# A change to a kernel

A Trainium2 kernel in Tile for eight cores. Each change is traced through the code before it is run; then its result is given, and at the end why.

## The inputs

From the reference program:

~~~python
kernel_name = 'mk_vit_tower_d1_tok_img1024_r4_d5178e'
~~~

The reference program's inputs, by name, type and shape, before any split over the cores:

~~~text
x: bfloat16 [4, 512, 256, 4]
L0_tok_weight: bfloat16 [256, 4]
L0_tok_weighted_sum: bfloat16 [256, 256]
L0_attn_qkv_w: bfloat16 [768, 256]
L0_attn_qkv_b: bfloat16 [768]
L0_attn_rpb: bfloat16 [16, 25]
L0_attn_proj_w: bfloat16 [256, 256]
L0_attn_proj_b: bfloat16 [256]
L0_ffn_controller: bfloat16 [256, 32, 4]
L0_ffn_f1: bfloat16 [256, 32, 4, 32]
L0_ffn_bias: bfloat16 [32, 4, 32]
L0_ffn_f2: bfloat16 [32, 4, 32, 256]
~~~

## The kernel

This version passes the check below.

~~~python
import numpy as np
import ml_dtypes
import concourse.bass as bass
from concourse import mybir
from concourse.libnrt import PhysicalAddress, get_dma_mask_from_physical, logical_to_physical_core_id
BF = mybir.dt.bfloat16
F32 = mybir.dt.float32
ACT = mybir.ActivationFunctionType
ALU = mybir.AluOpType
AX = mybir.AxisListType
NEG = -30000.0
def input_shard_spec():
    return {"x": (("core_a", "core_b"), None, None, None)}
def _f(ap, dims):
    return bass.AP(ap.tensor, ap.offset, [list(ap.ap[0])] + [list(d) for d in dims])
def _consts():
    bf = ml_dtypes.bfloat16
    p = np.arange(128)
    ident = np.eye(128, dtype=np.float32)
    flip = np.zeros((128, 128), np.float32)
    flip[p, (p // 32) * 32 + 31 - p % 32] = 1
    sumw = (p[:, None] // 32 == np.arange(64)[None, :] // 16).astype(np.float32)
    hm = ((p[:, None] // 16) % 4 == np.arange(128)[None, :] // 32).astype(np.float32)
    ca = np.concatenate([ident, flip, sumw, hm], axis=1).astype(bf)
    esel = np.zeros((128, 8, 128), np.float32)
    for s in range(8):
        for q in range(128):
            esel[16 * s + 4 * (q // 32) + q % 4, s, q] = 1
    gmask = ((p % 32) // 4)[:, None] == np.arange(256)[None, :] // 32
    tie = np.tile(np.linspace(0.0, 1e-6, 32).astype(np.float32), 8)
    hi = tie.astype(bf).astype(np.float32)
    tl = np.zeros((128, 128), np.float32)
    tr = np.zeros((128, 256), np.float32)
    tl[0:2] = 1
    tr[0] = hi
    tr[1] = tie - hi
    fbc = np.zeros((128, 128), np.float32)
    oneh = np.zeros((128, 32, 8, 4), np.float32)
    for t in range(32):
        oneh[t, t] = 1
    for e in range(4):
        fbc[32 + e] = np.where(p // 32 == e, 0.0, -1e30)
        oneh[32 + e, :, :, e] = 1
    cb = np.concatenate([esel.reshape(128, 1024), gmask, tl, tr, oneh.reshape(128, 1024)], axis=1).astype(bf)
    m = np.zeros((2, 128, 3, 44), np.float32)
    q = 31 - p % 32
    kk = np.arange(44)
    inter = (kk[None, :] >= q[:, None]) & (kk[None, :] <= q[:, None] + 12)
    k0 = kk - 6
    ni = np.maximum(q - 6, 0)
    start = (k0[None, :] >= ni[:, None]) & (k0[None, :] <= ni[:, None] + 12)
    k1 = 480 - 6 + kk
    ni = np.minimum(480 + q - 6, 512 - 13)
    end = (k1[None, :] >= ni[:, None]) & (k1[None, :] <= ni[:, None] + 12)
    for half in range(2):
        vs = [inter if half else start, inter, end if half else inter]
        for v in range(3):
            m[half, :, v] = np.where(vs[v], 0.0, NEG)
    return ca, cb, m.reshape(256, 132).astype(bf), fbc.astype(bf)
def kernel(tc, ins, outs):
    nc = tc.nc
    ins = {k: v[:] for k, v in ins.items()}
    out = outs[0][:]
    ca_np, cb_np, msk_np, fbc_np = _consts()
    ca_d = nc.inline_tensor(ca_np, name="ca_d")
    cb_d = nc.inline_tensor(cb_np, name="cb_d")
    msk_d = nc.inline_tensor(msk_np, name="msk_d")
    fbc_d = nc.inline_tensor(fbc_np, name="fbc_d")
    zero_d = nc.inline_tensor(np.zeros((1, 150), ml_dtypes.bfloat16), name="zero_d")
    pad_d = nc.dram_tensor("rpbpad", (1, 550), BF)
    with (
        tc.sbuf_pool(name="sb", bufs=1) as sb,
        tc.psum_pool(name="ph", bufs=1) as php,
        tc.psum_pool(name="ps", bufs=6) as psw,
    ):
        def T(shape, name, dt=BF, **k):
            return sb.tile(shape, dt, name=name, **k)
        def ps(shape, dt=F32):
            return psw.tile(shape, dt, name="w", tag="w")
        x2 = ins["x"].rearrange("b h i d -> (b h) (i d)")
        xo = [T([128, 1024], f"xo{t}") for t in range(2)]
        xh = T([32, 1024], "xh")
        ws = T([128, 2, 256], "ws")
        w4 = T([128, 2, 4], "w4")
        ca = T([128, 448], "ca")
        cb = T([128, 2688], "cb")
        msk = T([128, 132], "msk")
        qkvw = T([128, 6, 256], "qkvw")
        qkvb = T([128, 768], "qkvb")
        pjw = T([128, 2, 256], "pjw")
        pjb = T([128, 256], "pjb")
        ctl = T([128, 2, 128], "ctl")
        f1 = [T([128, 4096], f"f1_{t}") for t in range(2)]
        f2 = [T([128, 16, 256], f"f2_{t}") for t in range(2)]
        fbx = T([128, 128], "fbx")
        bias0 = T([128, 4, 44], "bias0")
        ones = T([128, 288], "ones")
        junk = T([128, 512], "junk")
        eps = T([128, 1], "eps", F32)
        ve = [T([128, 5, 4, 4, 16], f"ve{t}") for t in range(2)]
        pz = [[T([128, 8, 64], f"pz{t}{r}") for r in range(2)] for t in range(2)]
        every = [T([128, 7, 256], f"every{t}") for t in range(2)]
        def warm(n, cols=512, wk=None):
            wk = wk or ps([128, 512])
            for _ in range(n):
                nc.tensor.matmul(wk[:, 0:cols], lhsT=junk[:, 0:128], rhs=junk[:, 0:cols], start=True, stop=True)
        with tc.manual_schedule(engines={mybir.EngineType.PE, mybir.EngineType.Activation, mybir.EngineType.DVE, mybir.EngineType.Pool, mybir.EngineType.SP}):
            nc.vector.memset(junk[:], 0.0)
            nc.scalar.preload_act_table_set("natural_log_exp_and_others")
            nc.sync.dma_start(out=ca[:], in_=ca_d[:, :])
            nc.scalar.dma_start(out=w4[:], in_=ins["L0_tok_weight"].rearrange("(t p) d -> p t d", p=128))
            nc.scalar.dma_start(out=ws[:], in_=ins["L0_tok_weighted_sum"].rearrange("(t p) i -> p t i", p=128))
            nc.gpsimd.dma_start(out=pad_d[:, 75:475], in_=ins["L0_attn_rpb"].rearrange("h k -> (h k)").rearrange("(o k) -> o k", o=1))
            nc.gpsimd.dma_start(out=_f(pad_d[:, 0:1], [[475, 2], [1, 75]]), in_=_f(zero_d[:, 0:1], [[75, 2], [1, 75]]))
            pid = nc.sync.partition_id()
            half = nc.sync.snap(pid % 2)
            for t in range(2):
                nc.sync.dma_start(out=xo[t][:], in_=x2[bass.ds(half * 256 + t * 128, 128), :])
            nc.scalar.dma_start(out=xh[:], in_=x2[240:272, :])
            nc.sync.dma_start(out=qkvw[:], in_=ins["L0_attn_qkv_w"].rearrange("(t p) c -> p t c", p=128))
            nc.sync.dma_start(out=msk[:], in_=msk_d[bass.ds(half * 128, 128), :])
            for hp in range(4):
                nc.sync.dma_start(out=bias0[32 * hp:32 * hp + 32, :, :],
                                  in_=bass.AP(pad_d[:, :].tensor, hp * 25 + 50, [[1, 32], [100, 4], [1, 44]]))
            nc.sync.dma_start(out=pjw[:], in_=ins["L0_attn_proj_w"].rearrange("(t p) c -> p t c", p=128))
            nc.sync.dma_start(out=ctl[:], in_=ins["L0_ffn_controller"].rearrange("(t p) e s -> p t (e s)", p=128))
            nc.sync.dma_start(out=cb[:], in_=cb_d[:, :])
            nc.sync.dma_start(out=fbx[32:128, :], in_=fbc_d[32:128, :])
            nc.sync.dma_start(out=fbx[0:32, :], in_=ins["L0_ffn_bias"].rearrange("e s f -> (e s f)").rearrange("(t q) -> t q", q=128))
            f1d = ins["L0_ffn_f1"].rearrange("(t p) e s f -> p t (e s f)", p=128)
            f2d = ins["L0_ffn_f2"].rearrange("e s f d -> (e s f) d").rearrange("(t p) d -> p t d", p=128)
            for t in range(2):
                nc.sync.dma_start(out=f1[t][:], in_=f1d[:, t, :])
            for t in range(2):
                nc.sync.dma_start(out=f2[t][:], in_=f2d[:, 16 * t:16 * t + 16, :])
            warm(7)
            nc.vector.memset(eps[:], 1e-5)
            nc.vector.memset(ones[:], 0.0)
            nc.vector.memset(qkvb[:], 0.0)
            nc.vector.memset(pjb[:], 0.0)
            nc.vector.memset(ones[0:1, :], 1.0)
            nc.gpsimd.dma_start(out=qkvb[0:1, :], in_=ins["L0_attn_qkv_b"].rearrange("(o c) -> o c", o=1))
            nc.gpsimd.dma_start(out=pjb[0:1, :], in_=ins["L0_attn_proj_b"].rearrange("(o c) -> o c", o=1))
            for t in range(2):
                for r in range(2):
                    nc.gpsimd.memset(pz[t][r][:], 0.0)
            for t in range(2):
                nc.gpsimd.memset(ve[t][:], 0.0)
            bt = T([128, 2, 3, 2, 44], "bt")
            for r in range(2):
                for hf in range(2):
                    nc.gpsimd.tensor_tensor(out=bt[:, r, :, hf, :], in0=_f(bias0[:, 2 * hf + r, :], [[0, 3], [1, 44]]),
                                            in1=msk[:].rearrange("p (v k) -> p v k", v=3), op=ALU.add)
            ident = ca[:, 0:128]
            flip = ca[:, 128:256]
            sumw = ca[:, 256:320]
            esel = cb[:, 0:1024]
            gmask = cb[:, 1024:1280]
            tl = cb[:, 1280:1408]
            tr = cb[:, 1408:1664]
            oneh = cb[:, 1664:2688]
            def act(o, i, func=ACT.Copy, **k):
                nc.scalar.activation(out=o, in_=i, func=func, **k)
            def acopy(o, i):
                nc.scalar.copy(out=o, in_=i)
            def vcopy(o, i):
                nc.vector.tensor_copy(out=o, in_=i)
            h = [php.tile([128, 512], F32, name=f"h{t}") for t in range(2)]
            ht = [h[t][:, 0:256] for t in range(2)]
            w4f = T([128, 2, 4], "w4f", F32)
            wt = [T([128, 4, 256], f"wt{ih}") for ih in range(2)]
            xt = [T([128, 8, 128], f"xt{t}") for t in range(2)]
            xth = T([128, 8, 32], "xth")
            hn = [T([128, 256], f"hn{t}") for t in range(2)]
            hnh = T([32, 256], "hnh")
            qkvt = T([128, 2, 768], "qkvt")
            pjt = T([128, 2, 256], "pjt")
            hnt = T([128, 2, 256], "hnt")
            hnth = T([128, 2, 64], "hnth")
            kt = T([128, 2, 288], "kt")
            qe = [T([128, 2, 4, 4, 32], f"qe{t}") for t in range(2)]
            xn = [T([128, 256], f"xn{t}") for t in range(2)]
            xnt = [T([128, 2, 128], f"xnt{t}") for t in range(2)]
            pmT = T([128, 256], "pmT")
            pm = [T([128, 128], f"pm{t}") for t in range(2)]
            dt_ = T([128, 2, 8, 2, 64], "dt_")
            pe = [T([128, 8, 128], f"pe{t}") for t in range(2)]
            fo = [T([128, 256], f"fo{t}") for t in range(2)]
            it = [T([128, 8, 32], f"it{k}") for k in range(4)]
            inter = [T([128, 2, 256], f"inter{k}") for k in range(4)]
            def mm(o, l, r, start, stop, **k):
                nc.tensor.matmul(o, lhsT=l, rhs=r, start=start, stop=stop, skip_group_check=True, **k)
            def vmul(o, i, sc):
                nc.vector.tensor_scalar(out=o, in0=i, scalar1=sc, scalar2=None, op0=ALU.mult)
            def vrelu(o, i):
                nc.vector.tensor_scalar(out=o, in0=i, scalar1=0.0, scalar2=None, op0=ALU.max)
            def ln_stats(src, np_):
                st = sb.tile([np_, 6], F32, name="st", bufs=4)
                nc.vector.bn_stats(out=st[:], in_=src)
                return st
            def ln_aggr(st, np_):
                mvv = sb.tile([np_, 2], F32, name="mvv", bufs=4)
                nc.vector.bn_aggr(out=mvv[:], in_=st[:])
                return mvv
            def ln_rstd(mvv, np_):
                rs = sb.tile([np_, 2], F32, name="rs", bufs=4)
                act(rs[:, 0:1], mvv[:, 1:2], ACT.Ln, bias=eps[0:np_, :])
                act(rs[:, 1:2], rs[:, 0:1], ACT.Exp, scale=-0.5)
                return rs
            def ln_norm(dst, src, mvv, rs):
                nc.vector.tensor_scalar(out=dst, in0=src, scalar1=mvv[:, 0:1], scalar2=rs[:, 1:2], op0=ALU.subtract, op1=ALU.mult)
            def proj_bias(t):
                mm(ht[t], ones[:, 0:128], pjb[:], False, False)
            def chunk(src, c):
                ih, d = divmod(c, 4)
                return _f(src[:, 512 * ih + d:512 * ih + d + 1], [[4, 128]])
            def tok(dst, xt_):
                for c in range(8):
                    mm(dst, xt_[:, c, :], wt[c // 4][:, c % 4, :], c == 0, c == 7)
            def xtrans(t, cg):
                pt = ps([128, 4, 128], BF)
                for c in range(4):
                    nc.tensor.transpose(out=pt[:, c, :], in_=chunk(xo[t][:], 4 * cg + c), identity=ident)
                (acopy if t and not cg else vcopy)(xt[t][:, 4 * cg:4 * cg + 4, :], pt[:])
            vcopy(w4f[:], w4[:])
            dgs = [T([128, 4, 128], f"dg{oh}") for oh in range(2)]
            for oh in range(2):
                for d in range(4):
                    vmul(dgs[oh][:, d, :], ident, w4f[:, oh, d:d + 1])
            def wprod(oh, ih):
                pw = ps([128, 4, 128])
                mm(pw[:].rearrange("p a b -> p (a b)"), ws[:, oh, 128 * ih:128 * ih + 128], dgs[oh][:].rearrange("p a b -> p (a b)"), True, True)
                (vcopy if (oh, ih) == (0, 1) else acopy)(wt[ih][:, :, 128 * oh:128 * oh + 128], pw[:])
            for oh in range(2):
                for ih in range(2):
                    wprod(oh, ih)
            def hn_t(t):
                pt = ps([128, 2, 128], BF)
                for ch in range(2):
                    nc.tensor.transpose(out=pt[:, ch, :], in_=hn[t][:, 128 * ch:128 * ch + 128], identity=ident)
                (vcopy if t else acopy)(hnt[:, :, 128 * t:128 * t + 128], pt[:])
            qss = [T([128, 2, 128], f"qs{t}") for t in range(2)]
            def qproj(t):
                pq = ps([128, 2, 128])
                for hf in range(2):
                    for ch in range(2):
                        mm(pq[:, hf, :], qkvt[:, ch, 128 * hf:128 * hf + 128], hnt[:, ch, 128 * t:128 * t + 128], ch == 0, False)
                    mm(pq[:, hf, :], qkvb[:, 128 * hf:128 * hf + 128], ones[:, 0:128], False, True)
                return pq
            def qmask(t):
                nc.vector.tensor_tensor(out=qe[t][:].rearrange("p f b h q -> p (f b) h q"), in0=_f(qss[t][:, 0, 0:1], [[32, 8], [0, 4], [1, 32]]),
                                        in1=_f(ca[:, 320:321], [[0, 8], [32, 4], [1, 32]]), op=ALU.mult)
            xtrans(0, 0)
            xtrans(0, 1)
            pt = ps([128, 8, 32], BF)
            for c in range(8):
                nc.tensor.transpose(out=pt[:, c, :], in_=chunk(xh[:], c), identity=ident[0:32, 0:32])
            acopy(xth[:], pt[:])
            xtrans(1, 0)
            xtrans(1, 1)
            def qkvw_t(ch):
                pt = ps([128, 768], BF)
                for r in range(6):
                    nc.tensor.transpose(out=pt[:, 128 * r:128 * r + 128], in_=qkvw[:, r, 128 * ch:128 * ch + 128], identity=ident)
                return pt
            def score_bias(t):
                for r in range(2):
                    score_bias1(t, r)
            def score_bias1(t, r):
                ss = ps([128, 8, 44])[:]
                if True:
                    for n, (v, b0, nb) in enumerate([(0, 0, 1), (1, 1, 3)] if t == 0 else [(1, 0, 3), (2, 3, 1)]):
                        mm(ss[:, 2 * b0:2 * (b0 + nb), :], flip, _f(bt[:, r, v], [[0, nb], [44, 2], [1, 44]]), n == 0, False)
                    sm[t, r] = [ss, None]
            sm = {}
            tok(ht[0], xt[0])
            pq0 = qkvw_t(0)
            st0 = ln_stats(ht[0], 128)
            acopy(qkvt[:, 0, 0:256], pq0[:, 0:256])
            mv0 = ln_aggr(st0, 128)
            tok(ht[1], xt[1])
            rs0 = ln_rstd(mv0, 128)
            st1 = ln_stats(ht[1], 128)
            mv1 = ln_aggr(st1, 128)
            ln_norm(hn[0][:], ht[0], mv0, rs0)
            acopy(qkvt[:, 0, 256:768], pq0[:, 256:768])
            hh = ps([32, 256])
            tok(hh[:], xth)
            rs1 = ln_rstd(mv1, 128)
            ln_norm(hn[1][:], ht[1], mv1, rs1)
            sth = ln_stats(hh[:], 32)
            hn_t(0)
            pq1 = [ps([128, 256], BF), ps([128, 512], BF)]
            for r in range(6):
                nc.tensor.transpose(out=pq1[r >= 2][:, 128 * (r - 2 * (r >= 2)):128 * (r - 2 * (r >= 2)) + 128], in_=qkvw[:, r, 128:256], identity=ident)
            vcopy(qkvt[:, 1, 0:256], pq1[0][:])
            mvh = ln_aggr(sth, 32)
            acopy(qkvt[:, 1, 256:512], pq1[1][:, 0:256])
            score_bias1(0, 0)
            hn_t(1)
            score_bias1(0, 1)
            proj_bias(0)
            proj_bias(1)
            rsh = ln_rstd(mvh, 32)
            pq = qproj(0)
            act(qss[0][:], pq[:], scale=0.25)
            ln_norm(hnh[:], hh[:], mvh, rsh)
            nc.gpsimd.tensor_copy(out=_f(hnth[:, 0, 16:17], [[64, 2], [16, 2], [1, 16]]), in_=_f(hnt[:, 0, 0:1], [[256, 2], [240, 2], [1, 16]]))
            def kproj(dst, hf, src, start):
                for ch in range(2):
                    mm(dst, qkvt[:, ch, 256 + 128 * hf:384 + 128 * hf], src(ch), start and ch == 0, ch == 1)
            def vproj(t):
                vproj_out(t, vproj_mm(t))
            def vproj_mm(t):
                j0, nj = 5 * t, 5 - t
                pv = ps([128, 5, 64])
                for j in range(nj):
                    for ch in range(2):
                        for hp in range(4):
                            jj = j0 + j
                            src = hnth[:, ch, 4 * jj:4 * jj + 32] if jj in (0, 8) else hnt[:, ch, 32 * jj - 16:32 * jj + 16]
                            mm(pv[32 * hp:32 * hp + 32, j, :], src,
                               _f(qkvt[:, ch, 512 + 16 * hp:513 + 16 * hp], [[64, 4], [1, 16]]), ch == 0, False, tile_position=(0, 32 * hp))
                    for hp in range(4):
                        mm(pv[32 * hp:32 * hp + 32, j, :], ones[:, 0:32], _f(qkvb[:, 512 + 16 * hp:513 + 16 * hp], [[64, 4], [1, 16]]),
                           False, True, tile_position=(0, 32 * hp))
                return pv
            def vproj_out(t, pv):
                nj = 5 - t
                vs = T([128, 5, 64], "vs", bufs=2)
                acopy(vs[:, 0:nj, :], pv[:, 0:nj, :])
                for hp in range(4):
                    nc.gpsimd.tensor_copy(out=ve[t][32 * hp:32 * hp + 32, 0:nj, :, hp, :],
                                          in_=vs[32 * hp:32 * hp + 32, 0:nj, :].rearrange("p j (c d) -> p j c d", d=16))
                return vs
            def scores(t, bs):
                for b in bs:
                    for hf in range(2):
                        for r in range(2):
                            bg = 4 * t + b
                            mm(sm[t, r][0][:, 2 * b + hf, :], qe[t][64 * r:64 * r + 64, hf, b].rearrange("p a q -> p (a q)"),
                               kt[64 * r:64 * r + 64, hf, 32 * bg + 10:32 * bg + 54], False, b == bs[-1] and hf == 1)
            def rowmax(t, r):
                mx = T([128, 8], "mx", BF, bufs=4)
                nc.vector.tensor_reduce(out=mx[:], in_=sm[t, r][0], axis=AX.X, op=ALU.max, negate=True)
                sm[t, r][1] = mx
            def subm(t, r):
                s, mx = sm[t, r]
                mm(s.rearrange("p a b -> p (a b)"), ident, _f(mx[:], [[1, 8], [0, 44]]), False, True)
            def probs(t, r):
                act(pz[t][r][:, :, 10:54], sm[t, r][0], ACT.Exp)
                pTr = T([128, 8, 2, 32], "pT", bufs=4)
                nc.vector.transpose(out=pTr[:].rearrange("p a b q -> p (a b q)"), in_=pz[t][r][:].rearrange("p a b -> p (a b)"))
                pT[t, r] = pTr
            def sums(t):
                psm = [ps([128, 128]) for _ in range(2)]
                for r in range(2):
                    for hf in range(2):
                        for kb in range(2):
                            mm(psm[hf][64 * r:64 * r + 64].rearrange("p (b q) -> p b q", q=32), sumw, _f(pT[t, r][:, hf, kb, 0:1], [[128, 4], [1, 32]]), kb == 0, kb == 1)
                rl = T([128, 2, 128], "rl", F32, bufs=2)
                rc = T([128, 2, 128], "rc", F32, bufs=2)
                for hf in range(2):
                    act(rl[:, hf], psm[hf][:], ACT.Ln)
                for hf in range(2):
                    act(rc[:, hf], rl[:, hf], ACT.Exp, scale=-1.0)
                return rc
            def attend_mm(t, po, b):
                for hf in range(2):
                    for kb in range(2):
                        for r in range(2):
                            jj = 4 * t + b + kb
                            mm(po[64 * r:64 * r + 64, hf, 32 * b:32 * b + 32],
                               ve[jj // 5][:, jj % 5, 2 * hf + r].rearrange("p a d -> p (a d)"),
                               pT[t, r][:, 2 * b + hf, kb, :], kb == 0, kb == 1)
            def attend_out(t, po, rc):
                ot = T([128, 2, 128], "ot", bufs=2)
                for hf in range(2):
                    nc.vector.tensor_tensor(out=ot[:, hf], in0=po[:, hf], in1=rc[:, hf], op=ALU.mult)
                return ot
            def proj(t, ot):
                for hf in range(2):
                    mm(ht[t], ot[:, hf, :], pjt[:, hf, :], False, hf == 1)
            pqq = qproj(1)
            def kmain(hf):
                pk = h[hf][:, 256:512]
                kproj(pk, hf, lambda ch: hnt[:, ch, :], False)
                return pk
            pk0 = kmain(0)
            pt = ps([128, 2, 32], BF)
            for ch in range(2):
                nc.tensor.transpose(out=pt[:, ch, :], in_=hnh[:, 128 * ch:128 * ch + 128], identity=ident[0:32, 0:32])
            pk1 = kmain(1)
            qmask(0)
            act(qss[1][:], pqq[:], scale=0.25)
            acopy(kt[:, 0, 16:272], pk0)
            acopy(_f(hnth[:, 0, 0:1], [[64, 2], [48, 2], [1, 16]]), pt[:].rearrange("p c (s k) -> p c s k", k=16))
            acopy(kt[:, 1, 16:272], pk1)
            qmask(1)
            score_bias1(1, 0)
            pkh = ps([128, 2, 32])
            for hf in range(2):
                kproj(pkh[:, hf, :], hf, lambda ch: _f(hnth[:, ch, 0:1], [[48, 2], [1, 16]]), True)
            acopy(_f(kt[:, 0, 0:1], [[288, 2], [272, 2], [1, 16]]), pkh[:].rearrange("p c (s k) -> p c s k", k=16))
            score_bias1(1, 1)
            scores(0, (1, 2, 3))
            acopy(qkvt[:, 1, 512:768], pq1[1][:, 256:512])
            scores(0, (0,))
            scores(1, (0, 1, 2, 3))
            vproj(0)
            for t, r in ((0, 0), (0, 1), (1, 0), (1, 1)):
                rowmax(t, r)
            subm(0, 0)
            subm(0, 1)
            pv1 = vproj_mm(1)
            pT = {}
            probs(0, 0)
            probs(0, 1)
            vs1 = vproj_out(1, pv1)
            subm(1, 0)
            probs(1, 0)
            subm(1, 1)
            probs(1, 1)
            pt = ps([128, 2, 256], BF)
            for ch in range(2):
                for r in range(2):
                    nc.tensor.transpose(out=pt[:, ch, 128 * r:128 * r + 128], in_=pjw[:, r, 128 * ch:128 * ch + 128], identity=ident)
            acopy(pjt[:], pt[:])
            for t in range(2):
                nc.gpsimd.memset(every[t][:], 0.0)
            warm(1, 256)
            rc0 = sums(0)
            po0 = ps([128, 2, 128])
            for b in range(3):
                attend_mm(0, po0, b)
            attend_mm(0, po0, 3)
            ot0 = attend_out(0, po0, rc0)
            for hf in range(2):
                nc.vector.memset(h[hf][:, 256:512], 0.0)
            rc1 = sums(1)
            po1 = ps([128, 2, 128])
            for b in range(4):
                attend_mm(1, po1, b)
            proj(0, ot0)
            ot1 = attend_out(1, po1, rc1)
            st0 = ln_stats(ht[0], 128)
            mv0 = ln_aggr(st0, 128)
            bfull = [T([128, 256], f"bfull{k}") for k in range(2)]
            pb = [ps([128, 256]) for _ in range(2)]
            for k in range(2):
                mm(pb[k][:], fbx[:], oneh[:, 512 + 256 * k:768 + 256 * k], True, True)
                acopy(bfull[k][:], pb[k][:])
            rs0 = ln_rstd(mv0, 128)
            proj(1, ot1)
            warm(5, 256)
            st1 = ln_stats(ht[1], 128)
            mv1 = ln_aggr(st1, 128)
            rs1 = ln_rstd(mv1, 128)
            ln_norm(xn[0][:], ht[0], mv0, rs0)
            def xn_t(t):
                pt = [ps([128, 128], BF) for _ in range(2)]
                for ch in range(2):
                    nc.tensor.transpose(out=pt[ch][:], in_=xn[t][:, 128 * ch:128 * ch + 128], identity=ident)
                for ch in range(2):
                    (vcopy if t and ch else acopy)(xnt[t][:, ch, :], pt[ch][:])
            def route_tie():
                pl = ps([128, 4, 32])
                mm(pl[:].rearrange("p g t -> p (g t)"), tl, tr[:, 0:128], True, False)
                return pl
            def route_mm(t, pl):
                for ch in range(2):
                    mm(pl[:].rearrange("p g t -> p (g t)"), ctl[:, ch, :], xnt[t][:, ch, :], False, ch == 1)
            def route_out(t, pl):
                lm = T([128, 4], "lm", F32, bufs=2)
                nc.vector.tensor_reduce(out=lm[:], in_=pl[:], axis=AX.X, op=ALU.max)
                nc.vector.tensor_tensor(out=pmT[:, 128 * t:128 * t + 128].rearrange("p (g t) -> p g t", t=32), in0=pl[:], in1=_f(lm[:], [[1, 4], [0, 32]]), op=ALU.is_equal)
            def pm_t(t):
                nc.tensor.transpose(out=pmt[t][:], in_=pmT[:, 128 * t:128 * t + 128], identity=ident)
                acopy(pm[t][:], pmt[t][:])
            pds = {}
            def dispatch(t):
                for r in range(4):
                    low = t == 1 and r >= 2
                    pds[t, r] = pd = h[r - 2][:, 256:512].rearrange("p (d e) -> p d e", d=2) if low else W[4 * t + r][:, 0:256].rearrange("p (d e) -> p d e", d=2)
                    for d in range(2):
                        mm(pd[:, d, :], xn[t][32 * r:32 * r + 32, 128 * d:128 * d + 128], pm[t][32 * r:32 * r + 32, :], not low, True, tile_position=(32 * r, 0))
            def dt_out(t, r, eng, hs=(0, 1)):
                for_all = len(hs) == 2
                o = dt_[:, :, 4 * t + r] if for_all else dt_[:, hs[0], 4 * t + r]
                i = pds[t, r].rearrange("p d (h e) -> p h d e", h=2)
                eng(o, i if for_all else i[:, hs[0]])
            place = {(0, q): (q, 1) for q in range(4)} | {(1, 0): (4, 1), (1, 1): (5, 1), (1, 2): (0, 0), (1, 3): (1, 0)}
            def pps(t, q):
                b, u = place[t, q]
                return W[b][:, 256 * u:256 * u + 256].rearrange("p (j c) -> p j c", j=2)
            def expand(t, q, js=(0, 1)):
                for j in js:
                    s8 = 2 * q + j
                    mm(pps(t, q)[:, j, :], esel[:, 128 * s8:128 * s8 + 128], pmT[:, 128 * t:128 * t + 128], True, True)
            def expand_out(t, q):
                nc.vector.tensor_tensor(out=pe[t][:, 2 * q:2 * q + 2, :], in0=pps(t, q), in1=_f(gmask[:, 128 * t:128 * t + 1], [[0, 2], [1, 128]]), op=ALU.mult)
            xn_t(0)
            ln_norm(xn[1][:], ht[1], mv1, rs1)
            pl0 = route_tie()
            pl1 = route_tie()
            warm(2, 256)
            xn_t(1)
            route_mm(0, pl0)
            wk = ps([128, 512])
            warm(1, 256, wk)
            route_out(0, pl0)
            route_mm(1, pl1)
            warm(2, 256, wk)
            pmt = [ps([128, 128], BF) for _ in range(2)]
            W = [ps([128, 512]) for _ in range(6)]
            ipos = [W_[:, 0:256] for W_ in (W[4], W[5])] + [h[hf][:, 256:512] for hf in range(2)]
            def inner_bias(k):
                if k < 2:
                    mm(ipos[k], fbx[:], oneh[:, 256 * k:256 * k + 256], True, False)
                else:
                    acopy(ipos[k], bfull[k - 2][:])
            def inner(k):
                pi = ipos[k].rearrange("p (a b) -> p a b", b=32)
                for i in range(8):
                    ti = 8 * k + i
                    for d in range(2):
                        mm(pi[:, i, :], f1[d][:, 128 * ti:128 * ti + 128], _f(dt_[:, ti // 16, 0, d, 4 * (ti % 16):4 * (ti % 16) + 1], [[128, 8], [1, 4]]), False, i == 7 and d == 1)
                act(it[k][:], pi, ACT.Relu)
            opos = [(W[0], W[0]), (W[2], W[2]), (W[1], W[1]), (W[3], W[4])]
            def outer(k):
                for k2 in range(2):
                    u = k2 if k < 3 else 0
                    for c in range(4):
                        ti = 8 * k + 4 * k2 + c
                        mm(opos[k][k2][32 * c:32 * c + 32, 256 * u:256 * u + 256], it[k][:, 4 * k2 + c, :], f2[ti // 16][:, ti % 16, :], True, True, tile_position=(0, 32 * c))
            def combine(t, k):
                for s8 in (2 * k, 2 * k + 1):
                    mm(ht[t], pe[t][:, s8, :], inter[k][:, s8 % 2, :], False, s8 == 7)
            pm_t(0)
            route_out(1, pl1)
            for q in range(3):
                expand(0, q)
            expand(0, 3, (0,))
            pm_t(1)
            expand(0, 3, (1,))
            dispatch(0)
            dispatch(1)
            expand(1, 0)
            expand(1, 1)
            dt_out(0, 0, acopy)
            dt_out(0, 1, vcopy)
            dt_out(0, 2, acopy, (0,))
            dt_out(0, 3, vcopy, (0,))
            expand(1, 2)
            expand(1, 3)
            dt_out(1, 2, acopy, (0,))
            dt_out(1, 3, vcopy, (0,))
            dt_out(1, 0, acopy)
            dt_out(1, 1, vcopy, (0,))
            dt_out(0, 2, acopy, (1,))
            dt_out(1, 1, vcopy, (1,))
            dt_out(1, 2, acopy, (1,))
            dt_out(0, 3, vcopy, (1,))
            dt_out(1, 3, acopy, (1,))
            inner_bias(0)
            inner_bias(2)
            inner_bias(3)
            inner(0)
            inner_bias(1)
            inner(1)
            for t, q in ((0, 0), (1, 2), (0, 2), (0, 1), (1, 3), (0, 3), (1, 0)):
                expand_out(t, q)
            for k in range(2, 4):
                inner(k)
            for k in range(4):
                outer(k)
            for k in range(3):
                (vcopy if k == 1 else acopy)(inter[k][:].rearrange("p j c -> p (j c)"), opos[k][0][:])
            vcopy(inter[3][:, 0], W[3][:, 0:256])
            acopy(inter[3][:, 1], W[4][:, 0:256])
            expand_out(1, 1)
            for k in range(4):
                combine(0, k)
            acopy(fo[0][:], ht[0])
            for k in range(4):
                combine(1, k)
            vcopy(fo[1][:], ht[1])
        with tc.collective(replica_groups=[list(range(8))], shared_outs=[every[0][:], every[1][:]], sems=2) as cc:
            for arm in tc.SwitchCoreId([mybir.EngineType.Pool]):
                rank = arm.logical % 8
                if rank:
                    dst = PhysicalAddress.from_phys(
                        logical_to_physical_core_id(arm.logical - rank, arm.node_id_4), node_id=arm.node_id_4)
                    for t in range(2):
                        cc.remote_dma(every[t][:, rank - 1, :], fo[t][:], remote_sem=cc.sems[t], pid=dst.pnc, routing_id=dst.rid,
                                      dma_engine_mask=get_dma_mask_from_physical(arm.pa.phys, dst.phys))
                else:
                    base = arm.logical
                    cc.wait_entry_barrier(synchronizes=[every[0][:], every[1][:]])
                    for t in range(2):
                        n = 0
                        for r in range(1, 8):
                            src = logical_to_physical_core_id(base + r, arm.node_id_4)
                            n += bin(get_dma_mask_from_physical(src, arm.pa.phys)).count("1")
                        cc.wait_inc(cc.sems[t], n, acquire=[every[t][:]])
        of = out.rearrange("b h d -> (b h) d").rearrange("(r t p) d -> p t r d", p=128, t=2)
        with tc.manual_schedule(engines={mybir.EngineType.SP}):
            for t in range(2):
                nc.sync.dma_start(out=of[:, t, 0], in_=fo[t][:])
            nc.sync.dma_start(out=of[:, 0, 1:8], in_=every[0][:])
        nc.scalar.dma_start(out=of[:, 1, 1:8], in_=every[1][:])
~~~

## The check

Each version is built for the chip and then run in the instruction-level simulator with its race detector on. The run must end, and the outputs must be finite and agree with the reference within bounds. A version can fail by a data race, a semaphore race, a deadlock, NaN or inf, wrong values, a read of memory that it has not written, or a refusal by the build. The simulator fills memory that was never written with NaN and refuses most reads of bytes that still belong to an earlier tile. Tile gives a tile its slot at its first write; tiles of one tag take their slots in the order in which the code first writes them, while other ready work may be reordered; a deadlock over slots is found when the kernel is built.

## Change 1, to the kernel above

~~~diff
--- before.py
+++ after.py
@@ -56,16 +56,32 @@
         vs = [inter if half else start, inter, end if half else inter]
         for v in range(3):
             m[half, :, v] = np.where(vs[v], 0.0, NEG)
-    return ca, cb, m.reshape(256, 132).astype(bf), fbc.astype(bf)
+    m1 = np.zeros((2, 128, 2, 28), np.float32)
+    q = 15 - p % 16
+    kk = np.arange(28)
+    inter = (kk[None, :] >= q[:, None]) & (kk[None, :] <= q[:, None] + 12)
+    k1 = 496 - 6 + kk
+    ni = np.minimum(496 + q - 6, 512 - 13)
+    end = (k1[None, :] >= ni[:, None]) & (k1[None, :] <= ni[:, None] + 12)
+    for half in range(2):
+        for v, ok in enumerate([inter, end if half else inter]):
+            m1[half, :, v] = np.where(ok, 0.0, NEG)
+    msk = np.concatenate([m.reshape(256, 132), m1.reshape(256, 56)], axis=1).astype(bf)
+    flip1 = np.zeros((128, 128), np.float32)
+    flip1[p, (p // 16) * 16 + 15 - p % 16] = 1
+    hm1 = (p[:, None] // 16 == 4 * ((p[None, :] // 16) % 2) + p[None, :] // 32).astype(np.float32)
+    cc1 = np.concatenate([flip1, hm1], axis=1).astype(bf)
+    return ca, cb, msk, fbc.astype(bf), cc1
 def kernel(tc, ins, outs):
     nc = tc.nc
     ins = {k: v[:] for k, v in ins.items()}
     out = outs[0][:]
-    ca_np, cb_np, msk_np, fbc_np = _consts()
+    ca_np, cb_np, msk_np, fbc_np, cc_np = _consts()
     ca_d = nc.inline_tensor(ca_np, name="ca_d")
     cb_d = nc.inline_tensor(cb_np, name="cb_d")
     msk_d = nc.inline_tensor(msk_np, name="msk_d")
     fbc_d = nc.inline_tensor(fbc_np, name="fbc_d")
+    cc_d = nc.inline_tensor(cc_np, name="cc_d")
     zero_d = nc.inline_tensor(np.zeros((1, 150), ml_dtypes.bfloat16), name="zero_d")
     pad_d = nc.dram_tensor("rpbpad", (1, 550), BF)
     with (
@@ -84,7 +100,9 @@
         w4 = T([128, 2, 4], "w4")
         ca = T([128, 448], "ca")
         cb = T([128, 2688], "cb")
-        msk = T([128, 132], "msk")
+        msk = T([128, 188], "msk")
+        cc1 = T([128, 256], "cc1")
+        bias1 = T([128, 2, 28], "bias1")
         qkvw = T([128, 6, 256], "qkvw")
         qkvb = T([128, 768], "qkvb")
         pjw = T([128, 2, 256], "pjw")
@@ -97,8 +115,10 @@
         ones = T([128, 288], "ones")
         junk = T([128, 512], "junk")
         eps = T([128, 1], "eps", F32)
-        ve = [T([128, 5, 4, 4, 16], f"ve{t}") for t in range(2)]
-        pz = [[T([128, 8, 64], f"pz{t}{r}") for r in range(2)] for t in range(2)]
+        hnth = T([128, 2, 64], "hnth")
+        ve = [T([128, 5 + 3 * t, 4, 4, 16], f"ve{t}") for t in range(2)]
+        pz = [T([128, 8, 64], f"pz{r}") for r in range(2)]
+        pz1 = T([128, 16, 32], "pz1")
         every = [T([128, 7, 256], f"every{t}") for t in range(2)]
         def warm(n, cols=512, wk=None):
             wk = wk or ps([128, 512])
@@ -122,6 +142,11 @@
             for hp in range(4):
                 nc.sync.dma_start(out=bias0[32 * hp:32 * hp + 32, :, :],
                                   in_=bass.AP(pad_d[:, :].tensor, hp * 25 + 50, [[1, 32], [100, 4], [1, 44]]))
+            nc.sync.dma_start(out=cc1[:], in_=cc_d[:, :])
+            for hp in range(4):
+                for h2 in range(2):
+                    nc.sync.dma_start(out=bias1[32 * hp + 16 * h2:32 * hp + 16 * h2 + 16, :, :],
+                                      in_=bass.AP(pad_d[:, :].tensor, hp * 25 + h2 * 100 + 66, [[1, 16], [200, 2], [1, 28]]))
             nc.sync.dma_start(out=pjw[:], in_=ins["L0_attn_proj_w"].rearrange("(t p) c -> p t c", p=128))
             nc.sync.dma_start(out=ctl[:], in_=ins["L0_ffn_controller"].rearrange("(t p) e s -> p t (e s)", p=128))
             nc.sync.dma_start(out=cb[:], in_=cb_d[:, :])
@@ -141,16 +166,19 @@
             nc.vector.memset(ones[0:1, :], 1.0)
             nc.gpsimd.dma_start(out=qkvb[0:1, :], in_=ins["L0_attn_qkv_b"].rearrange("(o c) -> o c", o=1))
             nc.gpsimd.dma_start(out=pjb[0:1, :], in_=ins["L0_attn_proj_b"].rearrange("(o c) -> o c", o=1))
-            for t in range(2):
-                for r in range(2):
-                    nc.gpsimd.memset(pz[t][r][:], 0.0)
+            for z in (pz[0], pz[1], pz1, hnth):
+                nc.gpsimd.memset(z[:], 0.0)
             for t in range(2):
                 nc.gpsimd.memset(ve[t][:], 0.0)
             bt = T([128, 2, 3, 2, 44], "bt")
             for r in range(2):
                 for hf in range(2):
                     nc.gpsimd.tensor_tensor(out=bt[:, r, :, hf, :], in0=_f(bias0[:, 2 * hf + r, :], [[0, 3], [1, 44]]),
-                                            in1=msk[:].rearrange("p (v k) -> p v k", v=3), op=ALU.add)
+                                            in1=msk[:, 0:132].rearrange("p (v k) -> p v k", v=3), op=ALU.add)
+            bt1 = T([128, 2, 2, 28], "bt1")
+            for hf in range(2):
+                nc.gpsimd.tensor_tensor(out=bt1[:, :, hf, :], in0=_f(bias1[:, hf, :], [[0, 2], [1, 28]]),
+                                        in1=msk[:, 132:188].rearrange("p (v k) -> p v k", v=2), op=ALU.add)
             ident = ca[:, 0:128]
             flip = ca[:, 128:256]
             sumw = ca[:, 256:320]
@@ -176,9 +204,8 @@
             qkvt = T([128, 2, 768], "qkvt")
             pjt = T([128, 2, 256], "pjt")
             hnt = T([128, 2, 256], "hnt")
-            hnth = T([128, 2, 64], "hnth")
             kt = T([128, 2, 288], "kt")
-            qe = [T([128, 2, 4, 4, 32], f"qe{t}") for t in range(2)]
+            qe = [T([128, 2, 4, 4, 32], "qe0"), T([128, 2, 8, 8, 16], "qe1")]
             xn = [T([128, 256], f"xn{t}") for t in range(2)]
             xnt = [T([128, 2, 128], f"xnt{t}") for t in range(2)]
             pmT = T([128, 256], "pmT")
@@ -250,6 +277,9 @@
             def qmask(t):
                 nc.vector.tensor_tensor(out=qe[t][:].rearrange("p f b h q -> p (f b) h q"), in0=_f(qss[t][:, 0, 0:1], [[32, 8], [0, 4], [1, 32]]),
                                         in1=_f(ca[:, 320:321], [[0, 8], [32, 4], [1, 32]]), op=ALU.mult)
+            def qmask1(eng, n0, n1):
+                eng.tensor_tensor(out=qe[1][:].rearrange("p f b h q -> p (f b) h q")[:, n0:n1], in0=_f(qss[1][:].rearrange("p f q -> p (f q)")[:, 16 * n0:16 * n0 + 1], [[16, n1 - n0], [0, 8], [1, 16]]),
+                                  in1=_f(cc1[:, 128:129], [[0, n1 - n0], [16, 8], [1, 16]]), op=ALU.mult)
             xtrans(0, 0)
             xtrans(0, 1)
             pt = ps([128, 8, 32], BF)
@@ -263,9 +293,11 @@
                 for r in range(6):
                     nc.tensor.transpose(out=pt[:, 128 * r:128 * r + 128], in_=qkvw[:, r, 128 * ch:128 * ch + 128], identity=ident)
                 return pt
-            def score_bias(t):
-                for r in range(2):
-                    score_bias1(t, r)
+            def score_bias16():
+                ss = ps([128, 16, 28])
+                for n, (v, b0, nb) in enumerate([(0, 0, 7), (1, 7, 1)]):
+                    mm(ss[:, 2 * b0:2 * (b0 + nb), :], cc1[:, 0:128], _f(bt1[:, v, 0, 0:1], [[0, nb], [28, 2], [1, 28]]), n == 0, False)
+                sm[1] = [ss[:], None]
             def score_bias1(t, r):
                 ss = ps([128, 8, 44])[:]
                 if True:
@@ -298,6 +330,7 @@
             acopy(qkvt[:, 1, 256:512], pq1[1][:, 0:256])
             score_bias1(0, 0)
             hn_t(1)
+            vcopy(qkvt[:, 1, 512:768], pq1[1][:, 256:512])
             score_bias1(0, 1)
             proj_bias(0)
             proj_bias(1)
@@ -305,34 +338,29 @@
             pq = qproj(0)
             act(qss[0][:], pq[:], scale=0.25)
             ln_norm(hnh[:], hh[:], mvh, rsh)
-            nc.gpsimd.tensor_copy(out=_f(hnth[:, 0, 16:17], [[64, 2], [16, 2], [1, 16]]), in_=_f(hnt[:, 0, 0:1], [[256, 2], [240, 2], [1, 16]]))
+            nc.gpsimd.tensor_copy(out=hnth[:, :, 32:56], in_=hnt[:, :, 232:256])
+            nc.gpsimd.tensor_copy(out=hnth[:, :, 16:32], in_=hnt[:, :, 0:16])
             def kproj(dst, hf, src, start):
                 for ch in range(2):
                     mm(dst, qkvt[:, ch, 256 + 128 * hf:384 + 128 * hf], src(ch), start and ch == 0, ch == 1)
-            def vproj(t):
-                vproj_out(t, vproj_mm(t))
-            def vproj_mm(t):
-                j0, nj = 5 * t, 5 - t
-                pv = ps([128, 5, 64])
-                for j in range(nj):
+            def vproj_mm(t, js, pv):
+                for j in js:
+                    if t == 0:
+                        src = [hnth[:, ch, 0:32] if j == 0 else hnt[:, ch, 32 * j - 16:32 * j + 16] for ch in range(2)]
+                    else:
+                        src = [hnth[:, ch, 32:64] if j == 7 else hnt[:, ch, 120 + 16 * j:152 + 16 * j] for ch in range(2)]
                     for ch in range(2):
                         for hp in range(4):
-                            jj = j0 + j
-                            src = hnth[:, ch, 4 * jj:4 * jj + 32] if jj in (0, 8) else hnt[:, ch, 32 * jj - 16:32 * jj + 16]
-                            mm(pv[32 * hp:32 * hp + 32, j, :], src,
+                            mm(pv[32 * hp:32 * hp + 32, j, :], src[ch],
                                _f(qkvt[:, ch, 512 + 16 * hp:513 + 16 * hp], [[64, 4], [1, 16]]), ch == 0, False, tile_position=(0, 32 * hp))
                     for hp in range(4):
                         mm(pv[32 * hp:32 * hp + 32, j, :], ones[:, 0:32], _f(qkvb[:, 512 + 16 * hp:513 + 16 * hp], [[64, 4], [1, 16]]),
                            False, True, tile_position=(0, 32 * hp))
-                return pv
-            def vproj_out(t, pv):
-                nj = 5 - t
-                vs = T([128, 5, 64], "vs", bufs=2)
-                acopy(vs[:, 0:nj, :], pv[:, 0:nj, :])
-                for hp in range(4):
-                    nc.gpsimd.tensor_copy(out=ve[t][32 * hp:32 * hp + 32, 0:nj, :, hp, :],
-                                          in_=vs[32 * hp:32 * hp + 32, 0:nj, :].rearrange("p j (c d) -> p j c d", d=16))
-                return vs
+            vs = [T([128, 5 + 3 * t, 64], f"vs{t}") for t in range(2)]
+            def vexp(t, hp, eng):
+                eng(ve[t][32 * hp:32 * hp + 32, :, :, hp, :], vs[t][32 * hp:32 * hp + 32].rearrange("p j (c d) -> p j c d", d=16))
+            def gcopy(o, i):
+                nc.gpsimd.tensor_copy(out=o, in_=i)
             def scores(t, bs):
                 for b in bs:
                     for hf in range(2):
@@ -348,16 +376,19 @@
                 s, mx = sm[t, r]
                 mm(s.rearrange("p a b -> p (a b)"), ident, _f(mx[:], [[1, 8], [0, 44]]), False, True)
             def probs(t, r):
-                act(pz[t][r][:, :, 10:54], sm[t, r][0], ACT.Exp)
+                act(pz[r][:, :, 10:54], sm[t, r][0], ACT.Exp)
                 pTr = T([128, 8, 2, 32], "pT", bufs=4)
-                nc.vector.transpose(out=pTr[:].rearrange("p a b q -> p (a b q)"), in_=pz[t][r][:].rearrange("p a b -> p (a b)"))
+                nc.vector.transpose(out=pTr[:].rearrange("p a b q -> p (a b q)"), in_=pz[r][:].rearrange("p a b -> p (a b)"))
                 pT[t, r] = pTr
             def sums(t):
                 psm = [ps([128, 128]) for _ in range(2)]
                 for r in range(2):
                     for hf in range(2):
-                        for kb in range(2):
-                            mm(psm[hf][64 * r:64 * r + 64].rearrange("p (b q) -> p b q", q=32), sumw, _f(pT[t, r][:, hf, kb, 0:1], [[128, 4], [1, 32]]), kb == 0, kb == 1)
+                        if t == 0:
+                            for kb in range(2):
+                                mm(psm[hf][64 * r:64 * r + 64].rearrange("p (b q) -> p b q", q=32), sumw, _f(pT[t, r][:, hf, kb, 0:1], [[128, 4], [1, 32]]), kb == 0, kb == 1)
+                        else:
+                            mm(psm[hf][64 * r:64 * r + 64].rearrange("p (b q) -> p b q", q=16), sumw, _f(pT[1][:, 0, hf, r, 0:1], [[64, 8], [1, 16]]), True, True)
                 rl = T([128, 2, 128], "rl", F32, bufs=2)
                 rc = T([128, 2, 128], "rc", F32, bufs=2)
                 for hf in range(2):
@@ -365,14 +396,38 @@
                 for hf in range(2):
                     act(rc[:, hf], rl[:, hf], ACT.Exp, scale=-1.0)
                 return rc
-            def attend_mm(t, po, b):
+            def attend_mm(po, b):
                 for hf in range(2):
                     for kb in range(2):
                         for r in range(2):
-                            jj = 4 * t + b + kb
                             mm(po[64 * r:64 * r + 64, hf, 32 * b:32 * b + 32],
-                               ve[jj // 5][:, jj % 5, 2 * hf + r].rearrange("p a d -> p (a d)"),
-                               pT[t, r][:, 2 * b + hf, kb, :], kb == 0, kb == 1)
+                               ve[0][:, b + kb, 2 * hf + r].rearrange("p a d -> p (a d)"),
+                               pT[0, r][:, 2 * b + hf, kb, :], kb == 0, kb == 1)
+            def scores16():
+                for b in range(8):
+                    for hf in range(2):
+                        bg = 8 + b
+                        mm(sm[1][0][:, 2 * b + hf, :], qe[1][:, hf, b].rearrange("p a q -> p (a q)"),
+                           kt[:, hf, 16 * bg + 10:16 * bg + 38], False, b == 7 and hf == 1)
+            def rowmax16():
+                mx = T([128, 16], "mx1", BF)
+                nc.vector.tensor_reduce(out=mx[:], in_=sm[1][0], axis=AX.X, op=ALU.max, negate=True)
+                sm[1][1] = mx
+            def subm16():
+                s, mx = sm[1]
+                mm(s.rearrange("p a b -> p (a b)"), ident, _f(mx[:], [[1, 16], [0, 28]]), False, True)
+            def probs16():
+                act(pz1[:, :, 2:30], sm[1][0], ACT.Exp)
+                pTr = T([128, 8, 2, 2, 16], "pT1")
+                nc.vector.transpose(out=pTr[:].rearrange("p b f a q -> p (b f a q)"), in_=pz1[:].rearrange("p a b -> p (a b)"))
+                pT[1] = pTr
+            def attend16(po):
+                for b in range(8):
+                    for hf in range(2):
+                        for r in range(2):
+                            mm(po[64 * r:64 * r + 64, hf, 16 * b:16 * b + 16],
+                               ve[1][:, b, 2 * hf + r].rearrange("p a d -> p (a d)"),
+                               pT[1][:, b, hf, r, :], True, True)
             def attend_out(t, po, rc):
                 ot = T([128, 2, 128], "ot", bufs=2)
                 for hf in range(2):
@@ -394,53 +449,62 @@
             qmask(0)
             act(qss[1][:], pqq[:], scale=0.25)
             acopy(kt[:, 0, 16:272], pk0)
-            acopy(_f(hnth[:, 0, 0:1], [[64, 2], [48, 2], [1, 16]]), pt[:].rearrange("p c (s k) -> p c s k", k=16))
+            acopy(_f(hnth[:, 0, 8:9], [[64, 2], [48, 2], [1, 8]]), _f(pt[:, 0, 8:9], [[32, 2], [8, 2], [1, 8]]))
             acopy(kt[:, 1, 16:272], pk1)
-            qmask(1)
-            score_bias1(1, 0)
-            pkh = ps([128, 2, 32])
+            qmask1(nc.vector, 0, 12)
+            qmask1(nc.gpsimd, 12, 16)
+            score_bias16()
+            pkh = ps([128, 2, 16])
             for hf in range(2):
-                kproj(pkh[:, hf, :], hf, lambda ch: _f(hnth[:, ch, 0:1], [[48, 2], [1, 16]]), True)
-            acopy(_f(kt[:, 0, 0:1], [[288, 2], [272, 2], [1, 16]]), pkh[:].rearrange("p c (s k) -> p c s k", k=16))
-            score_bias1(1, 1)
+                kproj(pkh[:, hf, :], hf, lambda ch: _f(hnth[:, ch, 8:9], [[48, 2], [1, 8]]), True)
+            acopy(_f(kt[:, 0, 8:9], [[288, 2], [264, 2], [1, 8]]), pkh[:].rearrange("p c (s k) -> p c s k", k=8))
             scores(0, (1, 2, 3))
-            acopy(qkvt[:, 1, 512:768], pq1[1][:, 256:512])
             scores(0, (0,))
-            scores(1, (0, 1, 2, 3))
-            vproj(0)
-            for t, r in ((0, 0), (0, 1), (1, 0), (1, 1)):
-                rowmax(t, r)
+            pv0 = ps([128, 5, 64])
+            vproj_mm(0, (1, 2, 3), pv0)
+            scores16()
+            vproj_mm(0, (4, 0), pv0)
+            acopy(vs[0][:], pv0[:])
+            rowmax(0, 0)
+            rowmax(0, 1)
+            rowmax16()
+            vexp(0, 0, gcopy)
+            vexp(0, 1, gcopy)
+            vexp(0, 2, vcopy)
+            vexp(0, 3, vcopy)
             subm(0, 0)
             subm(0, 1)
-            pv1 = vproj_mm(1)
+            pv1 = ps([128, 8, 64])
+            vproj_mm(1, range(4), pv1)
+            subm16()
+            vproj_mm(1, range(4, 8), pv1)
             pT = {}
             probs(0, 0)
             probs(0, 1)
-            vs1 = vproj_out(1, pv1)
-            subm(1, 0)
-            probs(1, 0)
-            subm(1, 1)
-            probs(1, 1)
+            probs16()
+            acopy(vs[1][:], pv1[:])
+            vexp(1, 0, gcopy)
+            vexp(1, 1, acopy)
+            vexp(1, 2, vcopy)
+            vexp(1, 3, vcopy)
             pt = ps([128, 2, 256], BF)
             for ch in range(2):
                 for r in range(2):
                     nc.tensor.transpose(out=pt[:, ch, 128 * r:128 * r + 128], in_=pjw[:, r, 128 * ch:128 * ch + 128], identity=ident)
-            acopy(pjt[:], pt[:])
             for t in range(2):
                 nc.gpsimd.memset(every[t][:], 0.0)
             warm(1, 256)
             rc0 = sums(0)
             po0 = ps([128, 2, 128])
-            for b in range(3):
-                attend_mm(0, po0, b)
-            attend_mm(0, po0, 3)
+            for b in range(4):
+                attend_mm(po0, b)
+            acopy(pjt[:], pt[:])
             ot0 = attend_out(0, po0, rc0)
             for hf in range(2):
                 nc.vector.memset(h[hf][:, 256:512], 0.0)
             rc1 = sums(1)
             po1 = ps([128, 2, 128])
-            for b in range(4):
-                attend_mm(1, po1, b)
+            attend16(po1)
             proj(0, ot0)
             ot1 = attend_out(1, po1, rc1)
             st0 = ln_stats(ht[0], 128)
~~~

### Trace

1. Hunks in diff order.
- `_consts` adds `m1` (2x128x2x28), `flip1` and `hm1`. `msk` becomes 256x188, and `cc1` (128x256) is returned.
- The tiles `msk` (188 columns), `cc1`, `bias1` and an earlier `hnth` are declared. `ve1` grows to 8 blocks. `pz` goes from four tiles to two, and `pz1` [128,16,32] is added.
- Nine SP DMAs are added, for `cc1` and `bias1`.
- The Pool memsets become one loop over `(pz[0], pz[1], pz1, hnth)`, and `bt1` is built.
- `qe1` is [128,2,8,8,16]; `qmask1` and `score_bias16` are new.
- The copy of `qkvt[:, 1, 512:768]` moves to DVE, and the `hnth` fills change.
- `vproj_mm`, `vexp`, `sums`, `scores16`, `rowmax16`, `subm16`, `probs16` and `attend16` serve t = 1 in 16-query blocks.
- The main sequence is reordered, and `pjt` is copied later.

2. Mask, flip and bias. `bias1[32hp+16h2+i, hf, k]` reads pad index `25hp+100h2+66+i+200hf+k`. With i = 15-q this is 75 + 25*head + (k-q+6), where head = hp+4(h2+2hf). The old form, 50+i+k with i = 31-q, gives the same k-q+6. The largest index is 75+100+66+15+200+27 = 483, below 550 and inside the zero-filled tail. `flip1` sends row m to the partition whose q is m%16. For `end`, query 15 gets kk 9..21, inside 28. The indices agree.

3. Query mask. `hm1` compares p//16 with 4*(a%2)+a//2, where a = 2hp+h2. A feature in `qss` sits at p//16 = 4r+hp, so r = h2 matches. `qmask1` takes n = 8f+b at stride 16: 0..11 on DVE and 12..15 on Pool. All operands are in SBUF, and both inputs start at partition 0.

4. Keys and halos. Are unwritten `kt` columns read? Writes now cover 16:272, 8:16 and 272:280 (8+264). The reads run from column 10 (t = 0, b = 0) to 16*15+38 = 278. `hnth` holds 0:8 zeros, 8:16 from hnh 8:16, 16:32 from tokens 0..15, 32:56 from tokens 232..255, and 56:64 from hnh 16:24. Block j = 7 needs tokens 232..263, which is `hnth[:, ch, 32:64]`. Nothing unwritten is read.

5. Values and probabilities. Block j of t = 1 begins at token 120+16j. `pz1` column 2 is token 16bg-6, so column 0 is 16bg-8 = 120+16b for bg = 8+b. Each 32x32 transpose puts keys on partitions 32hp+k and (h2, q) on the columns, which `[128, 8, 2, 2, 16]` indexes as b, f, a, q. `attend16` and `sums` read those axes in that order. The values would be right.

6. PSUM. `ss` of 16x28 takes 1792 bytes and `pv1` of 8x64 takes 2048, one bank each. In `score_bias16`, `n == 0` sets start only on the first matmul, so the second overwrites cleared columns; the Trainium skill's PSUM page says a first matmul clears the bits over the whole bank on the quadrants that it writes. In `pv1` each j finishes before the next start clears bits.

7. Slots of tag `w` (6). At the `pjw` transposes the tiles `ss00`, `ss01`, `sm1`, `pv0`, `pv1` and `pt` are live at most: six. The warm tile needs `pv0` free, which `acopy(vs[0][:], pv0[:])` gives earlier on ACT. `psm` needs the score tiles, which the Exp activations free after earlier `subm` matmuls. `acopy(pjt[:], pt[:])` precedes `rc1` on ACT and `proj(0, ot0)` on PE. No cycle is found among these.

8. SBUF names and tags. Each tile made with `T` goes through `return sb.tile(shape, dt, name=name, **k)` in a pool with `bufs=1`. There is no variable assigned at that call, so tiles can be told apart only by `name`. The kernel itself relies on this: `T([128, 8, 2, 32], "pT", bufs=4)` has several slots under one name, as do `mx` and `ot`. Are all the new names distinct? `cc1`, `bias1`, `bt1`, `mx1`, `pT1`, `vs0`/`vs1`, `qe0`/`qe1` each appear once. But `pz = [T([128, 8, 64], f"pz{r}") for r in range(2)]` produces the names `pz0` and `pz1`, and the next line is `pz1 = T([128, 16, 32], "pz1")`. Two different tiles bear the name `pz1`. The old names were `pz00`, `pz01`, `pz10`, `pz11`, with no clash.

9. Consequence of the clash. Both tiles are 1024 bytes per partition and share one slot of tag `pz1`. The slot is taken at first write. The loop `for z in (pz[0], pz[1], pz1, hnth): nc.gpsimd.memset(z[:], 0.0)` writes `pz[1]` first, which takes the slot. The third trip, the memset of `pz1`, needs the slot back, so it must come after every access to `pz[1]`. The last of those is in `probs(0, 1)`: the Exp into `pz[r][:, :, 10:54]` and the DVE transpose out of it.

10. Can `probs(0, 1)` happen while that memset is held? It reads `sm[0, 1][0]`, which begins with `score_bias1(0, 1)`, a matmul over `bt`. `bt` is written by `nc.gpsimd.tensor_tensor(out=bt[:, r, :, hf, :], ...)`, after the memsets in the code. Pool is among the engines of `tc.manual_schedule`, so its instructions keep the code's order. The chain closes: the memset of `pz1` waits for the release of `pz[1]`; that release waits for the transpose; the transpose waits for the Exp; the Exp waits for scores over `bt`; and `bt` waits behind the memset on Pool. The `ve` memsets and the `hnth` fills stand behind it too. No other slot of that tag exists.

11. Remaining places. The `vexp` copies use starts 0, 32, 64 and 96 with matching input and output quadrants, and `ve` is zeroed in full before them. The DVE copy of `pq1[1]` shares its bank with an ACT read, and Tile orders such a pair. SBUF growth is a few KiB on a total far from the limit.

12. Weighing. The arithmetic, halos, PSUM groups and `w` slots all hold up. The duplicate name `pz1` makes a slot wait that can never be met, on every schedule that keeps Pool's order. It is expected to be met first, when the build allocates slots, as a deadlock. The remaining doubt is whether names alone decide the tag, which `pT` and `mx` strongly indicate.

Verdict before the run: it deadlocks (chance of passing: 4 in 100).

### Result

The version deadlocked.

~~~text
concourse.bass_interp.DeadlockException: Deadlock detected!
Tile pz1_132 (needed by I-190, InstMemset from kernel.py::170) is waiting for a slot of tag 'pz1' (without tag= or offset=, a tile's tag is its name) of pool 'sb' (bufs=1); all of that tag's slots are held by pz1_131.
If the tiles on a line above must be live at the same time, raise bufs= for their tag or give some of them another tag.
Core 0, ins I-191, InstMemset from kernel.py::170 deadlocked waiting for instruction I-190, InstMemset from kernel.py::170 to start in instruction I-191
Core 0, ins I-192, InstMemset from kernel.py::172 deadlocked waiting for instruction I-191, InstMemset from kernel.py::170 to start in instruction I-192
Core 0, ins I-193, InstMemset from kernel.py::172 deadlocked waiting for instruction I-192, InstMemset from kernel.py::172 to start in instruction I-193
Core 0, ins I-195, InstTensorTensor from kernel.py::176 deadlocked waiting for instruction I-193, InstMemset from kernel.py::172 to start in instruction I-195
Core 0, ins I-196, InstTensorTensor from kernel.py::176 deadlocked waiting for instruction I-195, InstTensorTensor from kernel.py::176 to start in instruction I-196
Core 0, ins I-197, InstTensorTensor from kernel.py::176 deadlocked waiting for instruction I-196, InstTensorTensor from kernel.py::176 to start in instruction I-197
Core 0, ins I-200, InstTensorTensor from kernel.py::180 deadlocked waiting for instruction I-198, InstTensorTensor from kernel.py::176 to start in instruction I-200
Core 0, ins I-201, InstTensorTensor from kernel.py::180 deadlocked waiting for instruction I-200, InstTensorTensor from kernel.py::180 to start in instruction I-201
Core 0, ins I-367, InstMatmult from kernel.py::219 deadlocked waiting for instruction I-195, InstTensorTens
~~~

## Trying a fix

Steps 8 to 10 found this fault. The message's tile pz1_132, needed by the memset I-190, waits for tag 'pz1' of pool 'sb' (bufs=1), held by pz1_131, the tile of pz[1]. A repair can supply distinct names; renaming the 16-query tile touches one line and keeps both tiles live.

~~~diff
--- before.py
+++ after.py
@@ -119,5 +119,5 @@
         ve = [T([128, 5 + 3 * t, 4, 4, 16], f"ve{t}") for t in range(2)]
         pz = [T([128, 8, 64], f"pz{r}") for r in range(2)]
-        pz1 = T([128, 16, 32], "pz1")
+        pz1 = T([128, 16, 32], "pzq")
         every = [T([128, 7, 256], f"every{t}") for t in range(2)]
         def warm(n, cols=512, wk=None):
~~~

With the name `pzq` the 16-query tile has its own slot, so the Pool memset no longer waits for the release of `pz[1]`, and the `bt` additions behind it can run. The cost is 1024 bytes per partition, small beside the space left. The risk is a second fault hidden so far: a cycle over the six slots of tag `w`, or an error in the new masks or halo columns. The trace found neither, so passing is likelier than not. Chance of passing: 80 in 100.

The patched version passed the check.

The pass confirms that the shared name was the fault and that no other fault stops this version in the simulator; the patched version was not run on a chip. The patch cures the fault: the 16-query tile has its own slot and both tiles stay live. It gives up no overlap and no part of the change, only 1024 bytes per partition that the change intended anyway.

## Why change 1 failed

Without `tag=` or `offset=`, a tile's tag is its name; the message states this rule, and `def T` passes only `name` to `sb.tile` unless `bufs` is added. Tiles that must be live together in a pool with `bufs=1` therefore need distinct names or tags, or a larger `bufs=` for the tag that they share. Before the change each formatted name of the `pz` tiles carried two digits, t and r, so none could equal another tile's name.

On a chip. The build stops while the instructions are being ordered, so no program exists and nothing reaches a chip.

The trace in hindsight. Step 8 decided it by expanding `f"pz{r}"` beside the literal `"pz1"`; steps 9 and 10 followed the slot to the cycle. Step 12 left one doubt, whether names alone decide the tag; the message settles that they do. Step 7 found no cycle over tag `w`, step 5 found the values right and step 11 closed the remaining places; the patched version, which differs by one name, bears them out in the simulator.

To carry over. When a change adds or renames tiles in a `bufs=1` pool whose tag defaults to the name, expand every formatted name and compare it with the literal ones. Two such tiles with one name and no larger `bufs=` share one slot, and if the first tile's last use depends on the second tile's first write, through data or, as here, through work that an engine's fixed order puts behind that write, the build deadlocks.
